# Start-up operand spreading on the Vector engine, small loads moved to the Activation queue, and a reordered schedule for the last two blocks

A Trainium2 kernel in raw Bass, reviewed for correctness before it was run.

## The reference

~~~python
import numpy as np
import jax
import jax.numpy as jnp
def _softmax(x, axis=-1):
    return jax.nn.softmax(x, axis=axis)
def _gelu(x):
    return jax.nn.gelu(x, approximate=True)
def _silu(x):
    return jax.nn.silu(x)
def _sigmoid(x):
    return jax.nn.sigmoid(x)
def _layernorm(x, axis=-1, eps=1e-05):
    m = jnp.mean(x, axis=axis, keepdims=True)
    v = jnp.var(x, axis=axis, keepdims=True)
    return (x - m) / jnp.sqrt(v + eps)
def _scatter_add(tgt, idx, src, axis=0):
    return tgt.at[idx].add(src)
def _segment_sum(src, seg, n):
    return jax.ops.segment_sum(src, seg, n)
kernel_name = 'mk_rec_standalone_d1_rec_r8_23d28b'
def setup_inputs(seed: int=0):
    np.random.seed(seed)
    _w = jnp.asarray
    def _rec_inputs():
        import jax
        import jax.numpy as jnp
        _rk = jax.random.key(seed)
        r_inputs = -0.000611745 + 1.00059 * jax.random.normal(jax.random.fold_in(_rk, 1), (2048, 39, 16), jnp.float32)
        return r_inputs
    r_inputs = _rec_inputs()
    def _L0_rec_setup():
        import jax, jax.numpy as jnp
        import numpy as np
        B, M, K = (512, 39, 16)
        CIN_LAYERS = [128, 128, 128]
        key = jax.random.key(seed)
        ks = jax.random.split(key, 8)
        inputs = jax.random.normal(ks[0], (B, M, K), jnp.float32)
        params = {}
        h = M
        for i, f in enumerate(CIN_LAYERS):
            params[f'W{i}'] = jax.random.normal(ks[1 + 2 * i], (h * M, f), jnp.float32) * 0.05
            params[f'b{i}'] = jnp.zeros((f,), jnp.float32)
            h = f // 2
        out_size = sum((f // 2 for f in CIN_LAYERS))
        params['W_lin'] = jax.random.normal(ks[7], (out_size, 1), jnp.float32) * 0.05
        return {'inputs': inputs, **params}
    _L0_rec_all = _L0_rec_setup()
    _L0_rec_in = {k: v for k, v in _L0_rec_all.items() if k in ('W0', 'b0', 'W1', 'b1', 'W2', 'b2', 'W_lin')}
    del _L0_rec_all
    return {'r_inputs': r_inputs, 'L0_rec_W0': _L0_rec_in['W0'], 'L0_rec_b0': _L0_rec_in['b0'], 'L0_rec_W1': _L0_rec_in['W1'], 'L0_rec_b1': _L0_rec_in['b1'], 'L0_rec_W2': _L0_rec_in['W2'], 'L0_rec_b2': _L0_rec_in['b2'], 'L0_rec_W_lin': _L0_rec_in['W_lin']}
def reference(r_inputs, L0_rec_W0, L0_rec_b0, L0_rec_W1, L0_rec_b1, L0_rec_W2, L0_rec_b2, L0_rec_W_lin):
    import jax
    import jax.numpy as jnp
    def _L0_rec_ref(inputs, W0, b0, W1, b1, W2, b2, W_lin):
        import jax, jax.numpy as jnp
        import numpy as np
        B, M, K = (512, 39, 16)
        CIN_LAYERS = [128, 128, 128]
        Ws = [W0, W1, W2]
        bs = [b0, b1, b2]
        x0 = inputs
        prev = inputs
        results = []
        for i, f in enumerate(CIN_LAYERS):
            h = prev.shape[1]
            Wr = Ws[i].reshape(h, M, f)
            z = jax.nn.relu(jnp.einsum('bhk,bmk,hmf->bfk', prev, x0, Wr) + bs[i][None, :, None])
            half = f // 2
            results.append(z[:, :half])
            prev = z[:, half:]
        pooled = jnp.sum(jnp.concatenate(results, axis=1), axis=-1)
        return pooled @ W_lin
    y = _L0_rec_ref(r_inputs, L0_rec_W0, L0_rec_b0, L0_rec_W1, L0_rec_b1, L0_rec_W2, L0_rec_b2, L0_rec_W_lin)
    return y
_drawn_inputs = setup_inputs
def setup_inputs(seed=0):
    import zlib
    import numpy as np
    out = dict(_drawn_inputs(seed))
    spreads = {'L0_rec_b0': (0.0, 0.1), 'L0_rec_b1': (0.0, 0.1), 'L0_rec_b2': (0.0, 0.458)}
    factors = {}
    for name, (base, spread) in spreads.items():
        noise = np.random.default_rng([zlib.crc32(name.encode()), seed]).standard_normal(out[name].shape)
        drawn = base * np.exp(spread * noise) if base else spread * noise
        out[name] = jnp.asarray(drawn.astype(out[name].dtype))
    for name, factor in factors.items():
        out[name] = (out[name] * factor).astype(out[name].dtype)
    return out
~~~

## The kernel before

This version passed the check below.

~~~python
from contextlib import ExitStack
import concourse.bass as bass
from concourse import mybir
F32 = mybir.dt.float32
ALU = mybir.AluOpType
ACT = mybir.ActivationFunctionType
P = 128
QUAD = 32
BANK = 512
def cin_kernel(nc, x, w0, w0_mirror, w1, w2, b0, b1, b2, w_lin, out, dims):
    BATCH, M, K, F = dims
    HALF = F // 2
    NBLK = x.shape[0]
    NB = x.shape[2]
    BB = NB // K
    D = (M + 1) // 2
    DPC = P // M
    C0 = (D - 2) // DPC
    IC = M - QUAD
    ROWS0 = [DPC * M + (IC if c < 2 else 0) for c in range(C0)]
    QPT = P // QUAD
    T = M // QPT
    T2, T1 = T, T + 1
    CHUNKS = [(0, t) for t in range(T)] + [(0, T2)] + [(1, t) for t in range(T)] + [(0, T1)]
    CH = len(CHUNKS)
    X0_GROUPS = [(0, 1), (1, 2), (2, 4), (4, C0)]
    XB_GROUPS = [(0, 1), (1, 3), (3, 5), (5, T)]
    NH = NB // BANK
    RING = 10
    U = 2
    assert NH == 2 and 2 * CH % RING == 0 and NBLK % U == 0 and HALF == 2 * QUAD and M == QPT * T + 3
    assert D == DPC * C0 + 2 and DPC * M + IC <= P
    STEPS = NBLK // U
    ROT_LOADS = [DPC + 1, DPC + 1, DPC, DPC]
    BC_LOADS = [QPT] * len(XB_GROUPS) + [3]
    SMALL = 7
    assert BATCH == P // QUAD * BANK
    with ExitStack() as ctx:
        def sb(name, shape):
            return ctx.enter_context(nc.sbuf_tensor(name, shape, F32))
        def ps(name, shape):
            return ctx.enter_context(nc.psum_tensor(name, shape, F32))
        def sem(name):
            return ctx.enter_context(nc.semaphore(name))
        w0_sb = sb("w0_sb", [P, C0 + 1, F])
        w1_sb = sb("w1_sb", [P, CH, F])
        w2_sb = sb("w2_sb", [P, CH, HALF])
        bias = sb("bias", [P, 3])
        wl_col = sb("wl_col", [P, 2])
        ones = sb("ones", [P, QUAD])
        x_rep = sb("x_rep", [P, NB])
        x_rot = sb("x_rot", [P, C0, NB])
        x_rep_s = sb("x_rep_s", [P, BANK])
        x_rot_s = sb("x_rot_s", [P, BANK])
        x_bc = sb("x_bc", [P, U, T + 2, NB])
        prev = [[sb(f"prev{l}{a}", [P, NB]) for a in range(2)] for l in (1, 2)]
        prod = sb("prod", [P, RING, NB])
        w0m_sb = prod[:, RING - 1, 0:(C0 + 1) * F].rearrange("p (c f) -> p c f", f=F)
        res01 = sb("res01", [P, NB])
        res2 = sb("res2", [P, BANK])
        sum01 = sb("sum01", [P, BB])
        sum2 = sb("sum2", [P, BB])
        pool01 = sb("pool01", [P, BATCH])
        pool2 = sb("pool2", [P, BB + BATCH])
        y_sb = sb("y_sb", [P, BANK])
        acc0 = ps("acc0", [P, NH, BANK])
        acc1 = ps("acc1", [P, NH, BANK])
        acc2 = ps("acc2", [P, BANK])
        acc_y = ps("acc_y", [P, BANK])
        w0_loaded = sem("w0_loaded")
        w0_cleared = sem("w0_cleared")
        w0_ready = sem("w0_ready")
        w1_loaded = sem("w1_loaded")
        w2_loaded = sem("w2_loaded")
        small_loaded = sem("small_loaded")
        ones_ready = sem("ones_ready")
        split_loaded = sem("split_loaded")
        rep_loaded = sem("rep_loaded")
        rot_loaded = [sem(f"rot_loaded{g}") for g in range(len(X0_GROUPS))]
        bc_loaded = [[sem(f"bc_loaded{u}{g}") for g in range(len(XB_GROUPS) + 1)]
                     for u in range(U)]
        prod0_ready = sem("prod0_ready")
        prod_ready = sem("prod_ready")
        chunk_used = sem("chunk_used")
        acc0_full = sem("acc0_full")
        prev_ready = [sem(f"prev{l}_ready") for l in (1, 2)]
        res01_ready = sem("res01_ready")
        res2_ready = sem("res2_ready")
        res2_cleared = sem("res2_cleared")
        sum01_ready = sem("sum01_ready")
        sum2_ready = sem("sum2_ready")
        pooled = sem("pooled")
        y_ready = sem("y_ready")
        y_copied = sem("y_copied")
        y_stored = sem("y_stored")
        block = ctx.enter_context(nc.Block())
        @block.sync
        def _(sp):
            def rows_of(i, first, ap, col=0):
                base = x[i, first:first + 1, col:NB]
                return bass.AP(tensor=base.tensor, offset=base.offset, ap=ap)
            def load_pairs(i):
                for h in range(NH):
                    rows = slice(HALF * h, HALF * h + HALF)
                    src = rows_of(i, IC, [[NB, QUAD], [0, 2], [1, BANK]], BANK * h)
                    sp.dma_start(x_rep_s[rows, :], src).then_inc(split_loaded, 16)
                    src = rows_of(i, IC + D - 2, [[NB, QUAD], [NB, 2], [1, BANK]], BANK * h)
                    sp.dma_start(x_rot_s[rows, :], src).then_inc(split_loaded, 16)
                for r, n in ((0, 48), (48, 48), (96, ROWS0[0] - 96)):
                    sp.dma_start(x_rep[r:r + n, :], x[i, r % M:r % M + n, :]).then_inc(rep_loaded, 16)
                for g, (c0, c1) in enumerate(X0_GROUPS):
                    for d in range(DPC):
                        src = rows_of(i, DPC * c0 + d, [[NB, M], [DPC * NB, c1 - c0], [1, NB]])
                        sp.dma_start(x_rot[M * d:M * d + M, c0:c1, :], src).then_inc(rot_loaded[g], 16)
                    if g < 2:
                        src = x[i, D - 2 + g:D - 2 + g + IC, :]
                        sp.dma_start(x_rot[DPC * M:DPC * M + IC, g, :], src).then_inc(rot_loaded[g], 16)
            def load_bc(i, u):
                for g, (t0, t1) in enumerate(XB_GROUPS):
                    for q in range(QPT):
                        src = rows_of(i, QPT * t0 + q, [[0, QUAD], [QPT * NB, t1 - t0], [1, NB]])
                        sp.dma_start(x_bc[QUAD * q:QUAD * q + QUAD, u, t0:t1, :], src).then_inc(bc_loaded[u][g], 16)
                for q in range(2):
                    src = rows_of(i, QPT * T + q, [[0, HALF], [1, NB]])
                    sp.dma_start(x_bc[HALF * q:HALF * q + HALF, u, T2, :], src).then_inc(bc_loaded[u][-1], 16)
                src = rows_of(i, M - 1, [[0, P], [1, NB]])
                sp.dma_start(x_bc[:, u, T1, :], src).then_inc(bc_loaded[u][-1], 16)
            load_pairs(0)
            sp.dma_start(bias[:, 0:1], b0).then_inc(small_loaded, 16)
            sp.dma_start(bias[:, 1:2], b1).then_inc(small_loaded, 16)
            for g in range(2):
                sp.dma_start(bias[HALF * g:HALF * g + HALF, 2:3], b2[0:HALF, :]).then_inc(small_loaded, 16)
                sp.dma_start(wl_col[HALF * g:HALF * g + HALF, 1:2],
                             w_lin[2 * HALF:3 * HALF, :]).then_inc(small_loaded, 16)
            sp.dma_start(wl_col[:, 0:1], w_lin[0:2 * HALF, :]).then_inc(small_loaded, 16)
            sp.dma_start(w1_sb[:], w1).then_inc(w1_loaded, 16)
            load_bc(0, 0)
            sp.dma_start(w2_sb[:], w2).then_inc(w2_loaded, 16)
            sp.wait_ge(acc0_full, 1)
            load_pairs(1)
            load_bc(1, 1)
            with sp.Fori(0, STEPS - 1) as j:
                for u in range(U):
                    i = j * U + u
                    sp.wait_ge(acc0_full, i + 2)
                    load_pairs(i + 2)
                    sp.wait_ge(prod_ready, i * (2 * CH) + 2 * CH)
                    load_bc(i + 2, u)
            sp.wait_ge(y_copied, 1)
            y_rows = y_sb[0:P - QUAD + 1:QUAD, :]
            sp.dma_start(out, y_rows).then_inc(y_stored, 16)
            sp.wait_ge(y_stored, 16)
        @block.vector
        def _(dve):
            def products0(i):
                dve.wait_ge(split_loaded, i * (32 * NH) + 32 * NH)
                nc.vector.tensor_tensor(x_rot_s[:], x_rot_s[:], x_rep_s[:], ALU.mult).then_inc(prod0_ready, 1)
                dve.wait_ge(rep_loaded, i * (16 * 3) + 16 * 3)
                for g, (c0, c1) in enumerate(X0_GROUPS):
                    dve.wait_ge(rot_loaded[g], i * (16 * ROT_LOADS[g]) + 16 * ROT_LOADS[g])
                    for c in range(c0, c1):
                        r = x_rot[0:ROWS0[c], c, :]
                        nc.vector.tensor_tensor(r, r, x_rep[0:ROWS0[c], :], ALU.mult).then_inc(prod0_ready, 1)
            def products(i, j, u, layer):
                first = i * (2 * CH) + (layer - 1) * CH
                group = {t0: g for g, (t0, _) in enumerate(XB_GROUPS)}
                group[T2] = len(XB_GROUPS)
                for c, (a, t) in enumerate(CHUNKS):
                    if layer == 1 and a == 0 and t in group:
                        n = 16 * BC_LOADS[group[t]]
                        dve.wait_ge(bc_loaded[u][group[t]], j * n + n)
                    if t == 0:
                        dve.wait_ge(prev_ready[layer - 1], i * 2 + a + 1)
                    dve.wait_ge(chunk_used, first + c + 1)
                    s = ((layer - 1) * CH + c) % RING
                    old, new = prev[layer - 1][a], x_bc[:, u, t, :]
                    if t < T1:
                        mul = nc.vector.tensor_tensor(prod[:, s, :], old[:], new, ALU.mult)
                    elif layer == 2:
                        mul = nc.vector.tensor_tensor(prod[0:HALF, s, :], old[0:HALF, :], new[0:HALF], ALU.mult)
                    else:
                        for h in range(NH):
                            k, n = slice(HALF * h, HALF * h + HALF), slice(BANK * h, BANK * h + BANK)
                            mul = nc.vector.tensor_tensor(prod[k, s, n], old[k, n], new[k, n], ALU.mult)
                    mul.then_inc(prod_ready, 1)
                    if layer == 2 and c == RING:
                        dve.wait_ge(res01_ready, i * 2 + 3)
                        channel_sum(sum01, res01).then_inc(sum01_ready, 1)
            def channel_sum(total, res):
                return nc.vector.tensor_reduce(total[:], res[:].rearrange("p (k b) -> p b k", b=BB),
                                               mybir.AxisListType.X, ALU.add)
            def channel_sum2(i):
                dve.wait_ge(res2_ready, i + 1)
                channel_sum(sum2, res2).then_inc(sum2_ready, 1)
            nc.vector.memset(ones[:], 1.0).then_inc(ones_ready, 1)
            nc.vector.memset(res2[:], 0.0).then_inc(res2_cleared, 1)
            dve.sem_inc(sum01_ready, 1)
            dve.wait_ge(w0_loaded, 32)
            nc.vector.memset(w0m_sb[0:M, 0, :], 0.0).then_inc(w0_cleared, 1)
            dve.wait_ge(w0_cleared, 1)
            nc.vector.tensor_tensor(w0_sb[:], w0_sb[:], w0m_sb, ALU.add).then_inc(w0_ready, 1)
            products0(0)
            with dve.Fori(0, STEPS - 1) as j:
                for u in range(U):
                    i = j * U + u
                    products(i, j, u, 1)
                    channel_sum2(i)
                    products0(i + 1)
                    products(i, j, u, 2)
            for u in range(U):
                i = (STEPS - 1) * U + u
                products(i, STEPS - 1, u, 1)
                channel_sum2(i)
                if u < U - 1:
                    products0(i + 1)
                products(i, STEPS - 1, u, 2)
            channel_sum2(NBLK)
            dve.wait_ge(y_ready, 1)
            nc.vector.tensor_copy(y_sb[:], acc_y[:]).then_inc(y_copied, 1)
        @block.tensor
        def _(pe):
            def split(acc, w, rhs, start, stop):
                for h in range(NH):
                    k = slice(HALF * h, HALF * h + HALF)
                    mm = nc.tensor.matmul(acc[:, h, :], w[k, :], rhs[h], start=start, stop=stop)
                return mm
            def full(acc, w, rhs, start, stop):
                for h in range(NH):
                    mm = nc.tensor.matmul(acc[:, h, :], w, rhs[:, BANK * h:BANK * h + BANK], start=start, stop=stop)
                return mm
            def keep_warm(n):
                for _ in range(n):
                    nc.tensor.matmul(acc_y[:], res2[:, 0:P], res2[:], start=True, stop=True)
            def layer0(i, first=False):
                if not first:
                    pe.wait_ge(res01_ready, i * 2)
                pe.wait_ge(prod0_ready, i * (C0 + 1) + 1)
                split(acc0, w0_sb[:, C0, :], [x_rot_s[0:HALF, :], x_rot_s[HALF:P, :]], True, False)
                for c in range(C0):
                    pe.wait_ge(prod0_ready, i * (C0 + 1) + c + 2)
                    k = ROWS0[c]
                    mm = full(acc0, w0_sb[0:k, c, :], x_rot[0:k, c, :], False, c == C0 - 1)
                mm.then_inc(acc0_full, 1)
            def layer1(i):
                pe.wait_ge(res01_ready, i * 2 + 1)
                for c in range(CH):
                    pe.wait_ge(prod_ready, i * (2 * CH) + c + 1)
                    s = c % RING
                    if c < CH - 1:
                        mm = full(acc1, w1_sb[:, c, :], prod[:, s, :], c == 0, False)
                    else:
                        mm = split(acc1, w1_sb[:, c, :], [prod[0:HALF, s, 0:BANK], prod[HALF:P, s, BANK:NB]],
                                   False, True)
                    mm.then_inc(chunk_used, 1)
            def layer2(i):
                pe.wait_ge(w2_loaded, 16)
                pe.wait_ge(res2_ready, i + 1)
                for c in range(CH):
                    if c < CH - 1:
                        pe.wait_ge(prod_ready, i * (2 * CH) + CH + (c + 1 if c < CH - 2 else CH))
                    k = P if c < CH - 1 else HALF
                    for h in range(NH):
                        mm = nc.tensor.matmul(acc2[HALF * h:HALF * h + HALF, :], w2_sb[0:k, c, :],
                                              prod[0:k, (CH + c) % RING, BANK * h:BANK * h + BANK],
                                              start=(c == 0), stop=(c == CH - 1))
                    mm.then_inc(chunk_used, 1)
            pe.sem_inc(chunk_used, RING)
            pe.wait_ge(res2_cleared, 1)
            keep_warm(5)
            pe.wait_ge(w0_ready, 1)
            layer0(0, first=True)
            keep_warm(4)
            pe.wait_ge(w1_loaded, 16)
            with pe.Fori(0, STEPS - 1) as j:
                for u in range(U):
                    i = j * U + u
                    layer1(i)
                    layer0(i + 1)
                    layer2(i)
            for u in range(U):
                i = (STEPS - 1) * U + u
                layer1(i)
                if u < U - 1:
                    layer0(i + 1)
                layer2(i)
            pe.wait_ge(ones_ready, 1)
            for g, (pool, skip) in enumerate(((pool01, 0), (pool2, BB))):
                pe.wait_ge(pooled, 2 * NBLK + g)
                for q in range(P // QUAD):
                    mm = nc.tensor.matmul(acc_y[QUAD * q:QUAD * q + QUAD, :], ones[:],
                                          pool[:, skip + BANK * q:skip + BANK * q + BANK],
                                          start=(g == 0), stop=(g == 1))
            mm.then_inc(y_ready, 1)
        @block.scalar
        def _(act):
            def spread(dst, acc, layer):
                src = acc[HALF:P, :, :].rearrange("p h n -> p (h n)")
                for g in range(2):
                    op = nc.scalar.activation(dst[0][HALF * g:HALF * g + HALF, :], src, ACT.Relu,
                                              bias=bias[HALF:P, layer:layer + 1])
                op.then_inc(prev_ready[layer], 1)
                for q in range(QPT):
                    h = HALF + QUAD * ((q + 1) % 2)
                    op = nc.scalar.activation(dst[1][QUAD * q:QUAD * q + QUAD, :],
                                              acc[h:h + QUAD, :, :].rearrange("p h n -> p (h n)"), ACT.Relu,
                                              bias=bias[h:h + QUAD, layer:layer + 1])
                op.then_inc(prev_ready[layer], 1)
            def keep01(acc, layer):
                nc.scalar.activation(res01[HALF * layer:HALF * layer + HALF, :],
                                     acc[0:HALF, :, :].rearrange("p h n -> p (h n)"), ACT.Relu,
                                     bias=bias[0:HALF, layer:layer + 1]).then_inc(res01_ready, 1)
            def evacuate0(i):
                act.wait_ge(acc0_full, i + 1)
                spread(prev[0], acc0, 0)
                act.wait_ge(sum01_ready, i + 1)
                keep01(acc0, 0)
            def evacuate1(i):
                act.wait_ge(chunk_used, i * (2 * CH) + RING + CH)
                spread(prev[1], acc1, 1)
                keep01(acc1, 1)
            def evacuate2(i):
                act.wait_ge(chunk_used, i * (2 * CH) + RING + 2 * CH)
                act.wait_ge(sum2_ready, i + 1)
                nc.scalar.activation(res2[:], acc2[:], ACT.Relu, bias=bias[:, 2:3]).then_inc(res2_ready, 1)
            def weigh(pool, column, total, g):
                act.wait_ge(small_loaded, 16 * SMALL)
                nc.scalar.activation(pool[:, bass.ds(column, BB)], total[:], ACT.Copy,
                                     scale=wl_col[:, g:g + 1]).then_inc(pooled, 1)
            def weigh01(i):
                act.wait_ge(sum01_ready, i + 2)
                weigh(pool01, i * BB, sum01, 0)
            def weigh2(i):
                act.wait_ge(sum2_ready, i + 1)
                weigh(pool2, i * BB, sum2, 1)
            act.dma_start(w0_sb[:], w0).then_inc(w0_loaded, 16)
            act.dma_start(w0m_sb, w0_mirror).then_inc(w0_loaded, 16)
            act.sem_inc(res01_ready, 1)
            act.wait_ge(res2_cleared, 1)
            nc.scalar.activation(sum2[0:1, 0:1], res2[0:1, 0:1], ACT.Relu)
            act.sem_inc(res2_ready, 1)
            act.wait_ge(small_loaded, 16 * SMALL)
            evacuate0(0)
            with act.Fori(0, STEPS - 1) as j:
                for u in range(U):
                    i = j * U + u
                    weigh2(i)
                    evacuate1(i)
                    evacuate0(i + 1)
                    weigh01(i)
                    evacuate2(i)
            for u in range(U):
                i = (STEPS - 1) * U + u
                weigh2(i)
                evacuate1(i)
                if u < U - 1:
                    evacuate0(i + 1)
                weigh01(i)
                evacuate2(i)
            weigh2(NBLK)
def kernel(r_inputs, L0_rec_W0, L0_rec_b0, L0_rec_W1, L0_rec_b1, L0_rec_W2, L0_rec_b2, L0_rec_W_lin):
    import numpy as np
    import concourse.bacc as bacc
    from concourse.bass_utils import run_bass_kernel_spmd
    x, W0, W1, W2 = (np.asarray(a) for a in (r_inputs, L0_rec_W0, L0_rec_W1, L0_rec_W2))
    BATCH, M, K = x.shape
    F = W0.shape[1]
    H = F // 2
    BB = 1024 // K
    D = (M + 1) // 2
    xb = x.reshape(BATCH // BB, BB, M, K).transpose(0, 2, 3, 1).reshape(BATCH // BB, M, K * BB)
    xb = np.concatenate([xb, xb[:, 0:D - 1]], axis=1)
    C0, IC = 6, M - 32
    c, p = np.meshgrid(np.arange(C0), np.arange(128), indexing="ij")
    extra = (p >= 3 * M) & (c < 2) & (p < 3 * M + IC)
    d, i = np.where(extra, D - 2 + c, 3 * c + np.minimum(p // M, 2)), p % M
    split = np.arange(128) % 64
    d = np.concatenate([d, D - 2 + split[None] % 2]).T
    i = np.concatenate([i, IC + split[None] // 2]).T
    W0 = W0.reshape(M, M, F)
    w0, w0_mirror = W0[i, (i + d) % M], W0[(i + d) % M, i]
    T = M // 4
    chunks = [(0, t) for t in range(T + 1)] + [(1, t) for t in range(T)] + [(0, T + 1)]
    q, r = np.divmod(np.arange(128), 32)
    h = np.stack([32 * ((q + a) % 2) + r for a, _ in chunks], axis=1)
    m = np.stack([4 * t + q if t < T else 4 * T + q // 2 if t == T else 0 * q + M - 1 for _, t in chunks], axis=1)
    w1, w2 = W1[h * M + m], W2[h * M + m][:, :, 0:H]
    ins = {"x": xb, "w0": w0, "w0_mirror": w0_mirror, "w1": w1, "w2": w2,
           "b0": np.asarray(L0_rec_b0).reshape(F, 1), "b1": np.asarray(L0_rec_b1).reshape(F, 1),
           "b2": np.asarray(L0_rec_b2).reshape(F, 1), "w_lin": np.asarray(L0_rec_W_lin)}
    nc = bacc.Bacc("TRN2", target_bir_lowering=False, num_devices=1, dynamic_dma_scratch_size=1024)
    arrays, args = {}, []
    for name, v in ins.items():
        arrays[name] = np.ascontiguousarray(v)
        args.append(nc.dram_tensor(name, v.shape, mybir.dt.from_np(v.dtype), kind="ExternalInput").ap())
    args.append(nc.dram_tensor("out", (4, BATCH // 4), F32, kind="ExternalOutput").ap())
    cin_kernel(nc, *args, (BATCH, M, K, F))
    r = run_bass_kernel_spmd(nc, [arrays], core_ids=[0])
    return r.results[0]["out"].reshape(BATCH, 1)
~~~

## The change

The change shortens both ends of the pipeline. At the start, the 39 rows of block 0 are loaded into `x_seed` and spread over the partitions by `stream_shuffle`, which replaces the broadcast DMAs of `load_bc(0, 0)`; the bias and output-weight loads move to the Activation queue. At the end, layer 2 of block 30 is cut after `TAIL` chunks and layer 1 of block 31 is placed in the gap, so that evacuation of one block is hidden behind products of the other. `y_sb` becomes a view of `x_seed` to pay for the new buffer.

~~~diff
--- before.py
+++ after.py
@@ -33,8 +33,10 @@
     STEPS = NBLK // U
     ROT_LOADS = [DPC + 1, DPC + 1, DPC, DPC]
     BC_LOADS = [QPT] * len(XB_GROUPS) + [3]
     SMALL = 7
+    TAIL = RING + 1
+    LAST = NBLK - 1
     assert BATCH == P // QUAD * BANK
     with ExitStack() as ctx:
         def sb(name, shape):
             return ctx.enter_context(nc.sbuf_tensor(name, shape, F32))
@@ -49,8 +51,9 @@
         wl_col = sb("wl_col", [P, 2])
         ones = sb("ones", [P, QUAD])
         x_rep = sb("x_rep", [P, NB])
         x_rot = sb("x_rot", [P, C0, NB])
+        x_seed = sb("x_seed", [P, NB])
         x_rep_s = sb("x_rep_s", [P, BANK])
         x_rot_s = sb("x_rot_s", [P, BANK])
         x_bc = sb("x_bc", [P, U, T + 2, NB])
         prev = [[sb(f"prev{l}{a}", [P, NB]) for a in range(2)] for l in (1, 2)]
@@ -61,9 +64,9 @@
         sum01 = sb("sum01", [P, BB])
         sum2 = sb("sum2", [P, BB])
         pool01 = sb("pool01", [P, BATCH])
         pool2 = sb("pool2", [P, BB + BATCH])
-        y_sb = sb("y_sb", [P, BANK])
+        y_sb = x_seed[:, 0:BANK]
         acc0 = ps("acc0", [P, NH, BANK])
         acc1 = ps("acc1", [P, NH, BANK])
         acc2 = ps("acc2", [P, BANK])
         acc_y = ps("acc_y", [P, BANK])
@@ -75,8 +78,10 @@
         small_loaded = sem("small_loaded")
         ones_ready = sem("ones_ready")
         split_loaded = sem("split_loaded")
         rep_loaded = sem("rep_loaded")
+        seed_loaded = sem("seed_loaded")
+        seed_spread = sem("seed_spread")
         rot_loaded = [sem(f"rot_loaded{g}") for g in range(len(X0_GROUPS))]
         bc_loaded = [[sem(f"bc_loaded{u}{g}") for g in range(len(XB_GROUPS) + 1)]
                      for u in range(U)]
         prod0_ready = sem("prod0_ready")
@@ -125,66 +130,88 @@
                     sp.dma_start(x_bc[HALF * q:HALF * q + HALF, u, T2, :], src).then_inc(bc_loaded[u][-1], 16)
                 src = rows_of(i, M - 1, [[0, P], [1, NB]])
                 sp.dma_start(x_bc[:, u, T1, :], src).then_inc(bc_loaded[u][-1], 16)
             load_pairs(0)
-            sp.dma_start(bias[:, 0:1], b0).then_inc(small_loaded, 16)
-            sp.dma_start(bias[:, 1:2], b1).then_inc(small_loaded, 16)
-            for g in range(2):
-                sp.dma_start(bias[HALF * g:HALF * g + HALF, 2:3], b2[0:HALF, :]).then_inc(small_loaded, 16)
-                sp.dma_start(wl_col[HALF * g:HALF * g + HALF, 1:2],
-                             w_lin[2 * HALF:3 * HALF, :]).then_inc(small_loaded, 16)
-            sp.dma_start(wl_col[:, 0:1], w_lin[0:2 * HALF, :]).then_inc(small_loaded, 16)
             sp.dma_start(w1_sb[:], w1).then_inc(w1_loaded, 16)
-            load_bc(0, 0)
             sp.dma_start(w2_sb[:], w2).then_inc(w2_loaded, 16)
             sp.wait_ge(acc0_full, 1)
             load_pairs(1)
             load_bc(1, 1)
-            with sp.Fori(0, STEPS - 1) as j:
+            for i in range(U):
+                sp.wait_ge(acc0_full, i + 2)
+                load_pairs(i + 2)
+                sp.wait_ge(prod_ready, i * (2 * CH) + 2 * CH)
+                load_bc(i + 2, i)
+            with sp.Fori(1, STEPS - 1) as j:
                 for u in range(U):
                     i = j * U + u
                     sp.wait_ge(acc0_full, i + 2)
                     load_pairs(i + 2)
                     sp.wait_ge(prod_ready, i * (2 * CH) + 2 * CH)
                     load_bc(i + 2, u)
             sp.wait_ge(y_copied, 1)
-            y_rows = y_sb[0:P - QUAD + 1:QUAD, :]
+            y_rows = x_seed[0:P - QUAD + 1:QUAD, 0:BANK]
             sp.dma_start(out, y_rows).then_inc(y_stored, 16)
             sp.wait_ge(y_stored, 16)
         @block.vector
         def _(dve):
-            def products0(i):
+            def seed(t):
+                rows = ((0, HALF, T), (HALF, P, T + 1)) if t == T2 else ((0, P, T + 2 if t == T1 else t),)
+                for r0, r1, row in rows:
+                    nc.vector.stream_shuffle(x_bc[r0:r1, 0, t, :], x_seed[r0:r1, :],
+                                             [row] * QUAD).then_inc(seed_spread, 1)
+            def products0(i, seeds=()):
                 dve.wait_ge(split_loaded, i * (32 * NH) + 32 * NH)
                 nc.vector.tensor_tensor(x_rot_s[:], x_rot_s[:], x_rep_s[:], ALU.mult).then_inc(prod0_ready, 1)
                 dve.wait_ge(rep_loaded, i * (16 * 3) + 16 * 3)
                 for g, (c0, c1) in enumerate(X0_GROUPS):
                     dve.wait_ge(rot_loaded[g], i * (16 * ROT_LOADS[g]) + 16 * ROT_LOADS[g])
                     for c in range(c0, c1):
                         r = x_rot[0:ROWS0[c], c, :]
                         nc.vector.tensor_tensor(r, r, x_rep[0:ROWS0[c], :], ALU.mult).then_inc(prod0_ready, 1)
-            def products(i, j, u, layer):
-                first = i * (2 * CH) + (layer - 1) * CH
+                        for t in seeds[c:c + 1]:
+                            seed(t)
+            def product(layer, c, u, slot):
+                a, t = CHUNKS[c]
+                old, new = prev[layer - 1][a], x_bc[:, u, t, :]
+                if t < T1:
+                    mul = nc.vector.tensor_tensor(prod[:, slot, :], old[:], new, ALU.mult)
+                elif layer == 2:
+                    mul = nc.vector.tensor_tensor(prod[0:HALF, slot, :], old[0:HALF, :], new[0:HALF], ALU.mult)
+                else:
+                    for h in range(NH):
+                        k, n = slice(HALF * h, HALF * h + HALF), slice(BANK * h, BANK * h + BANK)
+                        mul = nc.vector.tensor_tensor(prod[k, slot, n], old[k, n], new[k, n], ALU.mult)
+                mul.then_inc(prod_ready, 1)
+            def products1_seeded():
+                spread_by = {T2: T + 2, T1: T + 3}
+                for c, (a, t) in enumerate(CHUNKS):
+                    if a == 0 or t == T1:
+                        dve.wait_ge(seed_spread, spread_by.get(t, t + 1))
+                    if t == 0:
+                        dve.wait_ge(prev_ready[0], a + 1)
+                    dve.wait_ge(chunk_used, c + 1)
+                    product(1, c, 0, c % RING)
+                    if c in (4, 6, 8):
+                        seed({4: T - 1, 6: T2, 8: T1}[c])
+            def products1(i, u, loads, first, phase=0):
                 group = {t0: g for g, (t0, _) in enumerate(XB_GROUPS)}
                 group[T2] = len(XB_GROUPS)
                 for c, (a, t) in enumerate(CHUNKS):
-                    if layer == 1 and a == 0 and t in group:
-                        n = 16 * BC_LOADS[group[t]]
-                        dve.wait_ge(bc_loaded[u][group[t]], j * n + n)
+                    if a == 0 and t in group:
+                        dve.wait_ge(bc_loaded[u][group[t]], loads * (16 * BC_LOADS[group[t]]))
                     if t == 0:
-                        dve.wait_ge(prev_ready[layer - 1], i * 2 + a + 1)
+                        dve.wait_ge(prev_ready[0], i * 2 + a + 1)
                     dve.wait_ge(chunk_used, first + c + 1)
-                    s = ((layer - 1) * CH + c) % RING
-                    old, new = prev[layer - 1][a], x_bc[:, u, t, :]
-                    if t < T1:
-                        mul = nc.vector.tensor_tensor(prod[:, s, :], old[:], new, ALU.mult)
-                    elif layer == 2:
-                        mul = nc.vector.tensor_tensor(prod[0:HALF, s, :], old[0:HALF, :], new[0:HALF], ALU.mult)
-                    else:
-                        for h in range(NH):
-                            k, n = slice(HALF * h, HALF * h + HALF), slice(BANK * h, BANK * h + BANK)
-                            mul = nc.vector.tensor_tensor(prod[k, s, n], old[k, n], new[k, n], ALU.mult)
-                    mul.then_inc(prod_ready, 1)
-                    if layer == 2 and c == RING:
+                    product(1, c, u, (phase + c) % RING)
+            def products2(i, u, first, part=range(CH)):
+                for c in part:
+                    a, t = CHUNKS[c]
+                    if t == 0:
+                        dve.wait_ge(prev_ready[1], i * 2 + a + 1)
+                    dve.wait_ge(chunk_used, first + c + 1)
+                    product(2, c, u, c % RING)
+                    if c == TAIL:
                         dve.wait_ge(res01_ready, i * 2 + 3)
                         channel_sum(sum01, res01).then_inc(sum01_ready, 1)
             def channel_sum(total, res):
                 return nc.vector.tensor_reduce(total[:], res[:].rearrange("p (k b) -> p b k", b=BB),
@@ -198,26 +225,39 @@
             dve.wait_ge(w0_loaded, 32)
             nc.vector.memset(w0m_sb[0:M, 0, :], 0.0).then_inc(w0_cleared, 1)
             dve.wait_ge(w0_cleared, 1)
             nc.vector.tensor_tensor(w0_sb[:], w0_sb[:], w0m_sb, ALU.add).then_inc(w0_ready, 1)
-            products0(0)
-            with dve.Fori(0, STEPS - 1) as j:
+            dve.wait_ge(seed_loaded, 16 * 2 * QPT)
+            seed(0)
+            seed(1)
+            products0(0, range(2, 2 + C0))
+            for i in range(U):
+                if i == 0:
+                    products1_seeded()
+                else:
+                    products1(i, i, 1, i * (2 * CH))
+                channel_sum2(i)
+                products0(i + 1)
+                products2(i, i, i * (2 * CH) + CH)
+            with dve.Fori(1, STEPS - 1) as j:
                 for u in range(U):
                     i = j * U + u
-                    products(i, j, u, 1)
+                    products1(i, u, j + u, i * (2 * CH))
                     channel_sum2(i)
                     products0(i + 1)
-                    products(i, j, u, 2)
-            for u in range(U):
-                i = (STEPS - 1) * U + u
-                products(i, STEPS - 1, u, 1)
-                channel_sum2(i)
-                if u < U - 1:
-                    products0(i + 1)
-                products(i, STEPS - 1, u, 2)
+                    products2(i, u, i * (2 * CH) + CH)
+            n = (LAST - 1) * (2 * CH)
+            products1(LAST - 1, 0, STEPS - 1, n)
+            channel_sum2(LAST - 1)
+            products0(LAST)
+            products2(LAST - 1, 0, n + CH, range(TAIL))
+            products1(LAST, 1, STEPS, n + CH + TAIL, TAIL)
+            products2(LAST - 1, 0, n + 2 * CH, range(TAIL, CH))
+            products2(LAST, 1, n + 3 * CH)
+            channel_sum2(LAST)
             channel_sum2(NBLK)
             dve.wait_ge(y_ready, 1)
-            nc.vector.tensor_copy(y_sb[:], acc_y[:]).then_inc(y_copied, 1)
+            nc.vector.tensor_copy(y_sb, acc_y[:]).then_inc(y_copied, 1)
         @block.tensor
         def _(pe):
             def split(acc, w, rhs, start, stop):
                 for h in range(NH):
@@ -240,29 +280,29 @@
                     pe.wait_ge(prod0_ready, i * (C0 + 1) + c + 2)
                     k = ROWS0[c]
                     mm = full(acc0, w0_sb[0:k, c, :], x_rot[0:k, c, :], False, c == C0 - 1)
                 mm.then_inc(acc0_full, 1)
-            def layer1(i):
+            def layer1(i, first, phase=0):
                 pe.wait_ge(res01_ready, i * 2 + 1)
                 for c in range(CH):
-                    pe.wait_ge(prod_ready, i * (2 * CH) + c + 1)
-                    s = c % RING
+                    pe.wait_ge(prod_ready, first + c + 1)
+                    s = (phase + c) % RING
                     if c < CH - 1:
                         mm = full(acc1, w1_sb[:, c, :], prod[:, s, :], c == 0, False)
                     else:
                         mm = split(acc1, w1_sb[:, c, :], [prod[0:HALF, s, 0:BANK], prod[HALF:P, s, BANK:NB]],
                                    False, True)
                     mm.then_inc(chunk_used, 1)
-            def layer2(i):
+            def layer2(i, first, part=range(CH)):
                 pe.wait_ge(w2_loaded, 16)
                 pe.wait_ge(res2_ready, i + 1)
-                for c in range(CH):
+                for c in part:
                     if c < CH - 1:
-                        pe.wait_ge(prod_ready, i * (2 * CH) + CH + (c + 1 if c < CH - 2 else CH))
+                        pe.wait_ge(prod_ready, first + (c + 1 if c < CH - 2 else CH))
                     k = P if c < CH - 1 else HALF
                     for h in range(NH):
                         mm = nc.tensor.matmul(acc2[HALF * h:HALF * h + HALF, :], w2_sb[0:k, c, :],
-                                              prod[0:k, (CH + c) % RING, BANK * h:BANK * h + BANK],
+                                              prod[0:k, c % RING, BANK * h:BANK * h + BANK],
                                               start=(c == 0), stop=(c == CH - 1))
                     mm.then_inc(chunk_used, 1)
             pe.sem_inc(chunk_used, RING)
             pe.wait_ge(res2_cleared, 1)
@@ -273,17 +313,18 @@
             pe.wait_ge(w1_loaded, 16)
             with pe.Fori(0, STEPS - 1) as j:
                 for u in range(U):
                     i = j * U + u
-                    layer1(i)
+                    layer1(i, i * (2 * CH))
                     layer0(i + 1)
-                    layer2(i)
-            for u in range(U):
-                i = (STEPS - 1) * U + u
-                layer1(i)
-                if u < U - 1:
-                    layer0(i + 1)
-                layer2(i)
+                    layer2(i, i * (2 * CH) + CH)
+            n = (LAST - 1) * (2 * CH)
+            layer1(LAST - 1, n)
+            layer0(LAST)
+            layer2(LAST - 1, n + CH, range(TAIL))
+            layer1(LAST, n + CH + TAIL, TAIL)
+            layer2(LAST - 1, n + 2 * CH, range(TAIL, CH))
+            layer2(LAST, n + 3 * CH)
             pe.wait_ge(ones_ready, 1)
             for g, (pool, skip) in enumerate(((pool01, 0), (pool2, BB))):
                 pe.wait_ge(pooled, 2 * NBLK + g)
                 for q in range(P // QUAD):
@@ -313,14 +354,14 @@
                 act.wait_ge(acc0_full, i + 1)
                 spread(prev[0], acc0, 0)
                 act.wait_ge(sum01_ready, i + 1)
                 keep01(acc0, 0)
-            def evacuate1(i):
-                act.wait_ge(chunk_used, i * (2 * CH) + RING + CH)
+            def evacuate1(i, used):
+                act.wait_ge(chunk_used, used + RING)
                 spread(prev[1], acc1, 1)
                 keep01(acc1, 1)
-            def evacuate2(i):
-                act.wait_ge(chunk_used, i * (2 * CH) + RING + 2 * CH)
+            def evacuate2(i, used):
+                act.wait_ge(chunk_used, used + RING)
                 act.wait_ge(sum2_ready, i + 1)
                 nc.scalar.activation(res2[:], acc2[:], ACT.Relu, bias=bias[:, 2:3]).then_inc(res2_ready, 1)
             def weigh(pool, column, total, g):
                 act.wait_ge(small_loaded, 16 * SMALL)
@@ -333,8 +374,20 @@
                 act.wait_ge(sum2_ready, i + 1)
                 weigh(pool2, i * BB, sum2, 1)
             act.dma_start(w0_sb[:], w0).then_inc(w0_loaded, 16)
             act.dma_start(w0m_sb, w0_mirror).then_inc(w0_loaded, 16)
+            for q in range(QPT):
+                base = x[0, q:q + 1, :]
+                rows = bass.AP(tensor=base.tensor, offset=base.offset, ap=[[QPT * NB, T], [1, NB]])
+                act.dma_start(x_seed[QUAD * q:QUAD * q + T, :], rows).then_inc(seed_loaded, 16)
+                act.dma_start(x_seed[QUAD * q + T:QUAD * q + T + 3, :], x[0, QPT * T:M, :]).then_inc(seed_loaded, 16)
+            act.dma_start(bias[:, 0:1], b0).then_inc(small_loaded, 16)
+            act.dma_start(bias[:, 1:2], b1).then_inc(small_loaded, 16)
+            for g in range(2):
+                act.dma_start(bias[HALF * g:HALF * g + HALF, 2:3], b2[0:HALF, :]).then_inc(small_loaded, 16)
+                act.dma_start(wl_col[HALF * g:HALF * g + HALF, 1:2],
+                              w_lin[2 * HALF:3 * HALF, :]).then_inc(small_loaded, 16)
+            act.dma_start(wl_col[:, 0:1], w_lin[0:2 * HALF, :]).then_inc(small_loaded, 16)
             act.sem_inc(res01_ready, 1)
             act.wait_ge(res2_cleared, 1)
             nc.scalar.activation(sum2[0:1, 0:1], res2[0:1, 0:1], ACT.Relu)
             act.sem_inc(res2_ready, 1)
@@ -343,20 +396,23 @@
             with act.Fori(0, STEPS - 1) as j:
                 for u in range(U):
                     i = j * U + u
                     weigh2(i)
-                    evacuate1(i)
+                    evacuate1(i, i * (2 * CH) + CH)
                     evacuate0(i + 1)
                     weigh01(i)
-                    evacuate2(i)
-            for u in range(U):
-                i = (STEPS - 1) * U + u
-                weigh2(i)
-                evacuate1(i)
-                if u < U - 1:
-                    evacuate0(i + 1)
-                weigh01(i)
-                evacuate2(i)
+                    evacuate2(i, i * (2 * CH) + 2 * CH)
+            n = (LAST - 1) * (2 * CH)
+            weigh2(LAST - 1)
+            evacuate1(LAST - 1, n + CH)
+            evacuate0(LAST)
+            weigh01(LAST - 1)
+            act.wait_ge(prod_ready, n + 3 * CH)
+            evacuate1(LAST, n + 2 * CH + TAIL)
+            evacuate2(LAST - 1, n + 3 * CH)
+            weigh2(LAST)
+            weigh01(LAST)
+            evacuate2(LAST, n + 4 * CH)
             weigh2(NBLK)
 def kernel(r_inputs, L0_rec_W0, L0_rec_b0, L0_rec_W1, L0_rec_b1, L0_rec_W2, L0_rec_b2, L0_rec_W_lin):
     import numpy as np
     import concourse.bacc as bacc
~~~

## The check

The check is the build for the chip, then a run in the instruction-level simulator with its race detector on. The run must end, and the outputs must be finite and agree with the reference within bounds. The ways it can end:

A. it passes
B. a data race: two accesses to the same memory (SBUF, PSUM or DRAM) that nothing orders, a PSUM bank conflict among them
C. a semaphore race: a wait that different increments can meet, or an increment or clear that is not ordered with a wait and can change what the wait sees
D. deadlock or hang: instructions wait on each other for ever, whether the build finds the cycle, the simulator stops, or the run times out
E. NaN or inf turns up in an output or on the way
F. wrong values: finite, but they differ from the reference by more than the check allows
G. a read of memory that was never written or still holds another tile's data, or an access out of bounds
H. the build refuses the kernel: no space, an operand or instruction that the hardware rules do not allow, or a check of the builder such as low-precision accumulation
I. the chip stops the program with an error

## The review, before the run

Constants: NBLK=32, M=39, T=9, CH=20, RING=10, C0=6, TAIL=11, LAST=31, n=1200.

**Seeding.** Eight DMAs fill `x_seed`, and `dve.wait_ge(seed_loaded, 16 * 2 * QPT)` asks for 128, the full count. Quadrant q holds x[4t+q] at row t and x[36..38] at rows 9..11. Mask `[row] * QUAD` therefore reproduces `load_bc`: t<9 gives 4t+q, T2 gives rows 36 and 37 per half, T1 gives row 38.

`seed_spread` counts: seeds 0 and 1 give 2, six more inside `products0` give 8, then 9 after c=4, 11 after c=6 and 12 after c=8. The waits are t+1, 11 at c=9 and 12 at c=19. Each is met by an earlier instruction, so the same-engine read-after-write is ordered. `load_bc(2, 0)` waits for `prod_ready` 40, which lies behind every seed.

**Least trusted place.** `x_seed` rows 12..31 of each quadrant are never written, yet `x_seed[r0:r1, :]` names them as input. The mask selects only rows 0..11, so no NaN can reach `x_bc`. This fails only if the simulator judges the whole input view rather than the values produced.

**Load counts.** Slot u=0 no longer receives block 0. Block 2 needs `loads`=1 (j+u=1), block 3 needs 2, block 30 needs 15 (`STEPS - 1`) and block 31 needs 16 (`STEPS`). All match. SP peels i=0,1 and loops j=1..14, covering blocks 2..31 once. `small_loaded` still receives seven loads.

**Tail, ring indices.** The Vector engine's chunk ranges:
- 1200..1219: layer 1 of block 30
- 1220..1230: layer 2 of block 30, c<11
- 1231..1250: layer 1 of block 31
- 1251..1259: the rest of layer 2 of block 30
- 1260..1279: layer 2 of block 31

The Tensor engine uses the same bases. Slot equals global index mod 10 everywhere: `(phase + c) % RING` with phase 11 and base 1231, and `c % RING` with bases 1240 and 1260. `layer2` at c=18 waits for 1260, the right total.

**Tail, deadlock.** `evacuate0(31)` stops at `sum01_ready` 32, which comes from `channel_sum` of block 30 at c=11, now after `products1(LAST, ...)`. Those products need `prev_ready[0]` 63 and 64, raised by `spread` before that stop. The Tensor engine's `layer1(31)` needs `res01_ready` 63, from `evacuate1(30)`. No cycle results.

`weigh2(31)` waits for `channel_sum2(31)`, placed after `products2(31)`. That needs `prev_ready[1]` 64, `res01_ready` 65 and, through `layer2(31)`, `res2_ready` 32. All three are raised before `weigh2(31)`.

**Tail, reuse.** `evacuate1(31)` overwrites `prev[1]`, which the split layer 2 of block 30 still reads. `act.wait_ge(prod_ready, n + 3 * CH)` (1260) closes that.
- `res01` is protected by `sum01_ready` 32.
- `sum01` is rewritten after `res01_ready` 65, which follows `weigh01(30)`.
- `sum2` is rewritten for block 31 after `res2_ready` 33, behind `weigh2(31)`.
- `pooled` reaches 64 only with `weigh01(31)`, as the final product needs.

**PSUM.** The accumulation in `acc2` stays open while `layer1(31)` writes `acc1`. These are different banks, so its start flag cannot clear the open group, per the Trainium skill's "PSUM — Partial Sum Buffer". `acc1` is restarted after `res01_ready` 63 and `acc2` after `res2_ready` 32.

**Main loop.** Moving `channel_sum` from c=10 to c=11 needs two layer-2 chunks consumed, which does not depend on the Activation engine's blocked `evacuate0`.

**Space.** The buffers sum to about 226.7 kB per partition. The Trainium skill's "SBUF — State Buffer" gives 229,376 bytes active; less the 1024-byte scratch, about 1.6 kB remains. Keeping a separate `y_sb` would have overflowed. The alias is safe because the Vector engine waits for `seed_spread` 12, which covers every seed, before `tensor_copy(y_sb, ...)`.

**Shuffle operands.** They start at partitions 0 or 64, span whole quadrants and are fp32 on both sides. Numerics are unchanged.

Chances: A 77, B 4, C 1, D 3, E 4, F 2, G 5, H 3, I 1.

Forecast: A.

## The result

The version read memory that it had not written, or went out of bounds.

~~~text
RuntimeError: Attempt to read data for sbuf tensor x_seed (id: 14) accessed memory that's partially uninitialized
~~~

## The repair

A later version passed the same check. Against the failing version:

~~~diff
--- before.py
+++ after.py
@@ -79,6 +79,7 @@
         ones_ready = sem("ones_ready")
         split_loaded = sem("split_loaded")
         rep_loaded = sem("rep_loaded")
+        seed_cleared = sem("seed_cleared")
         seed_loaded = sem("seed_loaded")
         seed_spread = sem("seed_spread")
         rot_loaded = [sem(f"rot_loaded{g}") for g in range(len(X0_GROUPS))]
@@ -257,6 +258,9 @@
             channel_sum2(NBLK)
             dve.wait_ge(y_ready, 1)
             nc.vector.tensor_copy(y_sb, acc_y[:]).then_inc(y_copied, 1)
+        @block.gpsimd
+        def _(pool):
+            nc.gpsimd.memset(x_seed[:], 0.0).then_inc(seed_cleared, 1)
         @block.tensor
         def _(pe):
             def split(acc, w, rhs, start, stop):
@@ -375,6 +379,7 @@
                 weigh(pool2, i * BB, sum2, 1)
             act.dma_start(w0_sb[:], w0).then_inc(w0_loaded, 16)
             act.dma_start(w0m_sb, w0_mirror).then_inc(w0_loaded, 16)
+            act.wait_ge(seed_cleared, 1)
             for q in range(QPT):
                 base = x[0, q:q + 1, :]
                 rows = bass.AP(tensor=base.tensor, offset=base.offset, ap=[[QPT * NB, T], [1, NB]])
~~~

## Which parts matter

Each of these was run through the same check:

- only the part of the repair at lines 82 to 82 (from `seed_loaded = sem("seed_loaded")`) of the failing version: read memory that it had not written, or went out of bounds, as before
- the repair without its part at lines 260 to 260 (from `@block.tensor`) of the failing version: deadlocked ("DeadlockException: Deadlock detected! / simulate(): machine quiescent with 43 timeline(s) still parked — deadlock: /   core 0 I-1422: parked on DeviceAcquire { device: Engine { engine: PE, component: WAIT_STAGE }, role: OTHER, parts: DeviceParts { mask: 65535, mode: 0 } }")
- the repair without its part at lines 378 to 378 (from `for q in range(QPT):`) of the failing version: failed with a data race ("RaceCondition: Single-core race (core 0) / WRITE(x_seed) without proper synchronization with prior op WRITE(x_seed) which is Pool instruction #5, but this WRITE is only synchronized with Pool instructions through #4. The current op is SDMA packets on HWDGE queue of Activation (qActDynamicHW) engines 0,1,2,3,4,5,6,7,8 (#2 on engine 0). / Prior Instruction I-1413 :  PL Memset out=[dt.float32@x_seed_set:[[1024, 128], [1, 1024]]] mode=Const constant=0  update:S[seed_cleared]++1")

## Why

The fault is that `seed` names more of `x_seed` as its input than any instruction has written.

The only writers of `x_seed` before the seeds are the DMAs on the Activation queue. For each q they fill `x_seed[QUAD * q:QUAD * q + T, :]` and `x_seed[QUAD * q + T:QUAD * q + T + 3, :]`. With T = 9 and QUAD = 32 that is 12 partitions in each quadrant, so 48 of 128. The other 80 partitions, rows 12 to 31 of each quadrant, are never written before the read.

The Vector engine waits for all eight DMAs with `dve.wait_ge(seed_loaded, 16 * 2 * QPT)` and then calls `seed(0)`. For t = 0 the row tuple is `(0, P, ...)`, so the source operand is `x_seed[0:128, :]`. The mask `[row] * QUAD` picks one written row in each quadrant, but the operand covers all 128 partitions. The tool says `accessed memory that's partially uninitialized`, which fits 48 written partitions out of 128. Waiting longer would not help, since no load was missing.

The message names the tensor and not the instruction. The call follows by elimination. The other reader of `x_seed` is the final DMA of `x_seed[0:P - QUAD + 1:QUAD, 0:BANK]`, which comes after `tensor_copy(y_sb, acc_y[:])` has written those columns on every partition. `seed(0)` is the first reader in code order.

The repair has three working pieces.

- `nc.gpsimd.memset(x_seed[:], 0.0).then_inc(seed_cleared, 1)` gives all 128 partitions a value. This line removes the fault.
- `act.wait_ge(seed_cleared, 1)` puts the DMAs after the memset. The memset also writes the 48 partitions that the DMAs write, and the run without this line ended in a data race between the Activation queue's write and the Pool memset. The Vector engine needs no wait of its own, because `seed_loaded` reaches 128 only after DMAs that were issued after the clear.
- `seed_cleared = sem("seed_cleared")` only declares the semaphore. With that alone the version failed as before.

The run without the Pool block deadlocked. On Activation, the wait stands after the two weight DMAs and before the `x_seed` DMAs, and nothing increments `seed_cleared`. Activation therefore never issues those DMAs, and the Vector engine stops at its `seed_loaded` wait ahead of `products0`. The Tensor engine then has no `prod0_ready` to start `layer0(0, first=True)`. The tool's message names a parked PE instruction, and this chain is read from the code.

The memset satisfies a rule on the read and leaves the result alone: the mask never selects a row above 11, so the zeros do not reach `x_bc`. Nothing shown links the split tail, the moved bias loads or the `y_sb` alias to the fault, and all three remain in the version that passed. The evidence does not settle whether clearing only the 80 unwritten partitions would pass (not run), or what the added wait costs in time.

## On a chip

Probably only the checker objects: by the masks in the code each output partition takes its value from rows 0 to 11, and the Trainium skill's page "GPSIMD Engine Reference" says that the Vector engine's shuffle permutes or broadcasts and has no reduction path, so unselected rows should not reach `x_bc`. In the simulator the repaired version agreed with the reference with zeros in the unselected rows, which supports that reading. No run on a chip is shown.

## The review in hindsight

The review named the cause and chose another letter. Under "Least trusted place" it counted rows 12 to 31 as never written and saw that `x_seed[r0:r1, :]` names them as input. It then closed the point with "The mask selects only rows 0..11, so no NaN can reach `x_bc`" and gave G five in a hundred.

That step answers whether bad values spread, which is case E. Case G asks whether the operand reads unwritten bytes, and by the review's own finding it did: rows 12 to 31 of each quadrant are named and never written. The condition it left open, "only if the simulator judges the whole input view", was the rule that applied, and it was not weighed further.

The kernel held a hint. `nc.vector.memset(res2[:], 0.0)` runs before `keep_warm(5)` reads `res2`, although the warm-up products in `acc_y` are thrown away when the last matmuls start with `start=(g == 0)`. Block 0's sum of `res2` also lands in the first BB columns of `pool2`, which `skip` passes over. The existing code already initialised memory whose values do not matter.

The tail, ring and semaphore counts were not contradicted: those parts are unchanged in the version that passed.

## What to carry to other kernels

When an instruction selects by mask or index from a partly filled buffer, compare the whole extent of its source operand with what has been written, because the check here judged the operand and not the rows selected. Showing that unwritten values cannot reach the output answers a different question from whether they are read. When a memset fills the gaps and overlaps later loads, order the loads after it: without that wait, the run here ended in a data race.
